# Reordering of prologue loads and ScalarE copies, routing constant added on VectorE instead of by matmul, and a token-major layout for the expert output rows

A Trainium2 kernel in raw Bass, reviewed for correctness before it was run.

## The reference

~~~python
import numpy as np
import jax
import jax.numpy as jnp
def _softmax(x, axis=-1):
    return jax.nn.softmax(x, axis=axis)
def _gelu(x):
    return jax.nn.gelu(x, approximate=True)
def _silu(x):
    return jax.nn.silu(x)
def _sigmoid(x):
    return jax.nn.sigmoid(x)
def _layernorm(x, axis=-1, eps=1e-05):
    m = jnp.mean(x, axis=axis, keepdims=True)
    v = jnp.var(x, axis=axis, keepdims=True)
    return (x - m) / jnp.sqrt(v + eps)
def _scatter_add(tgt, idx, src, axis=0):
    return tgt.at[idx].add(src)
def _segment_sum(src, seg, n):
    return jax.ops.segment_sum(src, seg, n)
kernel_name = 'mk_seq_preln_d1_jaxref_r8_62a4be'
def setup_inputs(seed: int=0):
    np.random.seed(seed)
    _w = jnp.asarray
    def _L0_attn_setup():
        import jax, jax.numpy as jnp
        import numpy as np
        import math
        NUM_BUCKETS = 32
        MAX_DISTANCE = 128
        N_HEADS = 16
        D_KV = 64
        def _relative_position_bucket(relative_position, num_buckets=NUM_BUCKETS, max_distance=MAX_DISTANCE):
            num_buckets //= 2
            relative_buckets = (relative_position > 0).astype(jnp.int32) * num_buckets
            rp = jnp.abs(relative_position)
            max_exact = num_buckets // 2
            is_small = rp < max_exact
            rp_large = max_exact + (jnp.log(jnp.maximum(rp, 1).astype(jnp.float32) / max_exact) / math.log(max_distance / max_exact) * (num_buckets - max_exact)).astype(jnp.int32)
            rp_large = jnp.minimum(rp_large, num_buckets - 1)
            return relative_buckets + jnp.where(is_small, rp, rp_large)
        def compute_bias(rel_bias, q_len, k_len):
            ctx = jnp.arange(q_len)[:, None]
            mem = jnp.arange(k_len)[None, :]
            buckets = _relative_position_bucket(mem - ctx)
            values = rel_bias[buckets]
            return jnp.transpose(values, (2, 0, 1))[None]
        key = jax.random.key(seed)
        ks = jax.random.split(key, 6)
        d_model, inner = (128, N_HEADS * D_KV)
        s = 0.02
        return {'hidden_states': jax.random.normal(ks[0], (2, 256, d_model), jnp.float32), 'Wq': jax.random.normal(ks[1], (d_model, inner), jnp.float32) * s, 'Wk': jax.random.normal(ks[2], (d_model, inner), jnp.float32) * s, 'Wv': jax.random.normal(ks[3], (d_model, inner), jnp.float32) * s, 'Wo': jax.random.normal(ks[4], (inner, d_model), jnp.float32) * s, 'rel_bias': jax.random.normal(ks[5], (NUM_BUCKETS, N_HEADS), jnp.float32) * s}
    _L0_attn_in = _L0_attn_setup()
    def _L0_ffn_setup():
        import jax, jax.numpy as jnp
        import numpy as np
        B, L, D = (4, 64, 128)
        E, TOP_K = (16, 4)
        F = 4 * D
        key = jax.random.key(seed)
        ks = jax.random.split(key, 6)
        scale = 0.02
        return {'x': jax.random.normal(ks[0], (B, L, D), jnp.float32), 'keys': jax.random.normal(ks[1], (E, D), jnp.float32), 'w1': jax.random.normal(ks[2], (E, F, D), jnp.float32) * scale, 'b1': jnp.zeros((E, F), jnp.float32), 'w2': jax.random.normal(ks[3], (E, D, F), jnp.float32) * scale, 'b2': jnp.zeros((E, D), jnp.float32), 'rw': jax.random.normal(ks[4], (E, D), jnp.float32) * scale, 'rb': jnp.zeros((E,), jnp.float32)}
    _L0_ffn_in = _L0_ffn_setup()
    _d = {'L0_attn_hidden_states': _L0_attn_in['hidden_states'], 'L0_attn_Wq': _L0_attn_in['Wq'], 'L0_attn_Wk': _L0_attn_in['Wk'], 'L0_attn_Wv': _L0_attn_in['Wv'], 'L0_attn_Wo': _L0_attn_in['Wo'], 'L0_attn_rel_bias': _L0_attn_in['rel_bias'], 'L0_ffn_keys': _L0_ffn_in['keys'], 'L0_ffn_w1': _L0_ffn_in['w1'], 'L0_ffn_b1': _L0_ffn_in['b1'], 'L0_ffn_w2': _L0_ffn_in['w2'], 'L0_ffn_b2': _L0_ffn_in['b2'], 'L0_ffn_rw': _L0_ffn_in['rw'], 'L0_ffn_rb': _L0_ffn_in['rb']}
    _x0 = _d['L0_attn_hidden_states']
    _d['L0_attn_hidden_states'] = jax.random.normal(jax.random.fold_in(jax.random.key(seed), 1), (8, 512, 128), dtype=_x0.dtype)
    del _x0
    return _d
def reference(L0_attn_hidden_states, L0_attn_Wq, L0_attn_Wk, L0_attn_Wv, L0_attn_Wo, L0_attn_rel_bias, L0_ffn_keys, L0_ffn_w1, L0_ffn_b1, L0_ffn_w2, L0_ffn_b2, L0_ffn_rw, L0_ffn_rb):
    def _L0_attn_ref(hidden_states, Wq, Wk, Wv, Wo, rel_bias):
        import jax, jax.numpy as jnp
        import numpy as np
        import math
        NUM_BUCKETS = 32
        MAX_DISTANCE = 128
        N_HEADS = 16
        D_KV = 64
        def _relative_position_bucket(relative_position, num_buckets=NUM_BUCKETS, max_distance=MAX_DISTANCE):
            num_buckets //= 2
            relative_buckets = (relative_position > 0).astype(jnp.int32) * num_buckets
            rp = jnp.abs(relative_position)
            max_exact = num_buckets // 2
            is_small = rp < max_exact
            rp_large = max_exact + (jnp.log(jnp.maximum(rp, 1).astype(jnp.float32) / max_exact) / math.log(max_distance / max_exact) * (num_buckets - max_exact)).astype(jnp.int32)
            rp_large = jnp.minimum(rp_large, num_buckets - 1)
            return relative_buckets + jnp.where(is_small, rp, rp_large)
        def compute_bias(rel_bias, q_len, k_len):
            ctx = jnp.arange(q_len)[:, None]
            mem = jnp.arange(k_len)[None, :]
            buckets = _relative_position_bucket(mem - ctx)
            values = rel_bias[buckets]
            return jnp.transpose(values, (2, 0, 1))[None]
        B, S, D = hidden_states.shape
        def split_heads(x):
            return x.reshape(B, S, N_HEADS, D_KV).transpose(0, 2, 1, 3)
        q = split_heads(hidden_states @ Wq)
        k = split_heads(hidden_states @ Wk)
        v = split_heads(hidden_states @ Wv)
        scores = jnp.einsum('bhqd,bhkd->bhqk', q, k)
        scores = scores + compute_bias(rel_bias, S, S)
        attn = jax.nn.softmax(scores, axis=-1)
        ctx = jnp.einsum('bhqk,bhkd->bhqd', attn, v)
        ctx = ctx.transpose(0, 2, 1, 3).reshape(B, S, N_HEADS * D_KV)
        return ctx @ Wo
    def _L0_ffn_ref(x, keys, w1, b1, w2, b2, rw, rb):
        import jax, jax.numpy as jnp
        import numpy as np
        B, L, D = (4, 64, 128)
        E, TOP_K = (16, 4)
        F = 4 * D
        diff = x[:, :, None, :] - keys
        dist2 = jnp.sum(diff * diff, axis=-1)
        logits = -dist2 + jnp.einsum('bld,ed->ble', x, rw) + rb
        topv, topi = jax.lax.top_k(logits, TOP_K)
        w = jax.nn.softmax(topv, axis=-1)
        hidden = jax.nn.gelu(jnp.einsum('bld,efd->blef', x, w1) + b1, approximate=False)
        exp_out = jnp.einsum('blef,edf->bled', hidden, w2) + b2
        sel = jnp.take_along_axis(exp_out, topi[..., None], axis=2)
        fused = jnp.sum(w[..., None] * sel, axis=2)
        return fused
    x = L0_attn_hidden_states
    x = x + _L0_attn_ref(_layernorm(x, axis=-1), L0_attn_Wq, L0_attn_Wk, L0_attn_Wv, L0_attn_Wo, L0_attn_rel_bias)
    x = x + _L0_ffn_ref(_layernorm(x, axis=-1), L0_ffn_keys, L0_ffn_w1, L0_ffn_b1, L0_ffn_w2, L0_ffn_b2, L0_ffn_rw, L0_ffn_rb)
    return x
_drawn_inputs = setup_inputs
def setup_inputs(seed=0):
    import zlib
    import numpy as np
    out = dict(_drawn_inputs(seed))
    spreads = {'L0_ffn_b1': (0.0, 1.648), 'L0_ffn_b2': (0.0, 0.433), 'L0_ffn_rb': (0.0, 2.0)}
    factors = {'L0_attn_Wq': 8.0,
     'L0_attn_Wk': 8.0,
     'L0_attn_Wv': 6.119,
     'L0_attn_Wo': 6.143,
     'L0_attn_rel_bias': 8.0,
     'L0_ffn_rw': 64.0,
     'L0_ffn_w1': 5.314,
     'L0_ffn_w2': 2.98}
    for name, (base, spread) in spreads.items():
        noise = np.random.default_rng([zlib.crc32(name.encode()), seed]).standard_normal(out[name].shape)
        drawn = base * np.exp(spread * noise) if base else spread * noise
        out[name] = jnp.asarray(drawn.astype(out[name].dtype))
    for name, factor in factors.items():
        out[name] = (out[name] * factor).astype(out[name].dtype)
    return out
~~~

## The kernel before

This version passed the check below.

Parts that the change does not touch are left out, as marked.

~~~python
from contextlib import ExitStack
import concourse.bass as bass
from concourse import mybir
F32 = mybir.dt.float32
F32R = mybir.dt.float32r
BF16 = mybir.dt.bfloat16
U32 = mybir.dt.uint32
I32 = mybir.dt.int32
ALU = mybir.AluOpType
ACT = mybir.ActivationFunctionType
AX = mybir.AxisListType
P = 128
DH = 64
TC = 4
TOP = 4
EPS = 1e-5
BIG = 3.0e38
def layer_kernel(nc, x, wq, wk, wv, wo, rel_bias, onehot, ident, expert_no, before_tok, region, home_row, pad,
                 block_no, upto, seg_row, par_step, experts, b2, keys_t, rw_t, rb, out):
    T, D = x.shape
    S = TC * P
    NB = T // S
    LAST = NB - 1
    NCH = T // P
    H = wq.shape[1] // DH
    NPR = H // 2
    NE = rb.shape[1]
    F = experts.shape[2] * P // (P + D + 1)
    FC = F // P
    NBUCKET = rel_bias.shape[0]
    ROLL = 2 * S
    STRIP = S + (TC - 1) * P
    NEAR = 3 * P
    FAR = (STRIP - NEAR) // 2
    VW = 2 * P
    TILES = 2 * TC
    CHUNKS = NPR * TILES
    PIECES = 4 * NPR
    BC = 2
    BLK = BC * P
    REGION = T + BLK
    UN = 8
    NBLK = (T * TOP + NE * (BLK - 1)) // BLK
    NTAB = -(-NBLK // UN) * UN
    REST = (NBLK - 1) // UN
    END = NBLK - REST * UN
    NSEG = 2 * NE
    EARLY = 4 * UN
    assert EARLY <= ((T - S) * TOP - NE * (BLK - 1)) // BLK
    PEEL = 2 * UN
    LAG = 2
    BCH = 512 // BLK
    W2, B1, B2 = F, 2 * F, 2 * F + FC
    EW = B2 + D
    CH_D = TC // 2
    SUM_D, SUM_P = TOP * CH_D, TOP
    YB = 4
    LD_EX = NE * 2 * 16
    LD_R = 11 * 16
    with ExitStack() as ctx:
        def sb(name, shape, dt=F32, stack=ctx):
            return stack.enter_context(nc.sbuf_tensor(name, shape, dt))
        def sem(name):
            return ctx.enter_context(nc.semaphore(name))
        x_all = sb("x_all", [P, NCH, D])
        idn = sb("idn", [P, P])
        minus_half = sb("minus_half", [P, TC])
        stats = sb("stats", [P, 2, TC, 6])
        moments = sb("moments", [P, 2, TC, 2])
        var_eps = sb("var_eps", [P, 2, TC])
        rstd = sb("rstd", [P, 2, TC])
        xt = sb("xt", [P, S])
        keys_sb = sb("keys_sb", [P, NE])
        rw_sb = sb("rw_sb", [P, NE])
        keys2 = sb("keys2", [P, NE])
        rk = sb("rk", [P, NE])
        lrow = sb("lrow", [1, NE])
        lconst = sb("lconst", [1, NE])
        ones = sb("ones", [P, P])
        eno = sb("eno", [P, NE])
        region_sb = sb("region_sb", [P, NE])
        carry = sb("carry", [P, NE])
        home_sb = sb("home_sb", [P, NCH, TOP])
        pad_sb = sb("pad_sb", [P, BC * (D + 1)])
        blkno_sb = sb("blkno_sb", [1, NTAB])
        upto_sb = sb("upto_sb", [1, NE, NE])
        par_at = sb("par_at", [1, NTAB], I32)
        row_at = sb("row_at", [1, NTAB], I32)
        nblk = sb("nblk", [1, NSEG])
        nblk_i = sb("nblk_i", [1, NE], I32)
# ... lines 91 to 112 left out
        PROBS = 2 * 2 * TC * S
        AHEAD = max(0, NE * EW - H * STRIP - PROBS // 2)
# ... lines 115 to 135 left out
        ctxt = sb("ctxt", [P, 2, S], stack=attn)
        stage = [probt[:, 0, 2 * n:2 * n + 2, :].rearrange("p a m -> p (a m)") for n in range(2)] + \
                [probt[:, 1, 0:2, :].rearrange("p a m -> p (a m)")]
        scratch = shared[:, AHEAD + H * STRIP:]
        onehot_sb = scratch[0:NBUCKET, 0:ROLL].rearrange("p (a m) -> p a m", a=2)
        roll_sb = scratch[0:H, ROLL:2 * ROLL].rearrange("p (a m) -> p a m", a=2)
        late = scratch[:, PROBS // 2:]
        before_sb = late[:, 0:P]
        far_sb = late[:, P:P + 2 * H].rearrange("p (a h) -> p a h", a=2)
        roll_dram = nc.dram_tensor("roll_dram", [H, ROLL], F32, kind="Internal").ap()
        xs_dram = nc.dram_tensor("xs_dram", [NE * REGION + BLK, D + 1], F32, kind="Internal").ap()
        y_dram = nc.dram_tensor("y_dram", [TOP * T, D], F32, kind="Internal").ap()
        banks = [ctx.enter_context(nc.psum_tensor(f"bank{n}", [P, 512], F32)) for n in range(8)]
        ps_prj, ps_s, ps_t, ps_c, ps_o = banks[0:2], banks[2:4], banks[4:6], banks[6], banks[7]
        ld_x0, ld_x1, ld_x, ld_c, ld_w = sem("ld_x0"), sem("ld_x1"), sem("ld_x"), sem("ld_c"), [sem(f"ld_w{n}") for n in "kqv"]
        ld_wo, roll_st, ld_strip = sem("ld_wo"), sem("roll_st"), [sem(f"ld_strip{g}") for g in range(H // TC)]
        ld_r, one_rdy, bf_rdy = sem("ld_r"), sem("one_rdy"), sem("bf_rdy")
        w_hi_rdy, w_lo_rdy = sem("w_hi_rdy"), sem("w_lo_rdy")
        roll_mm, roll_cp = sem("roll_mm"), sem("roll_cp")
        far_mm, far_cp, far_rdy, far_late = sem("far_mm"), sem("far_cp"), sem("far_rdy"), sem("far_late")
        half_rdy = sem("half_rdy")
        st_rdy, mv_rdy, ve_rdy, rstd_rdy, xn_rdy = (sem(n) for n in ("st_rdy", "mv_rdy", "ve_rdy", "rstd_rdy", "xn_rdy"))
        xt_rdy, xhi_rdy, xlo_rdy = sem("xt_rdy"), sem("xhi_rdy"), sem("xlo_rdy")
        k_rdy, q_rdy, v_rdy = sem("k_rdy"), sem("q_rdy"), sem("v_rdy")
        hi_rdy, lo_rdy, v_cp = sem("hi_rdy"), sem("lo_rdy"), sem("v_cp")
# ... lines 161 to 204 left out
        def route_act(act, n, stage_no):
            if stage_no == 0:
                act.wait_ge(xt2_rdy, n + 1)
                act.activation(xt[:], ps_c[:], ACT.Copy).then_inc(xcp_rdy, 1)
            else:
                act.wait_ge(diff_rdy, n + 1)
                act.activation(ev[:], diff[:], ACT.Exp).then_inc(ev_rdy, 1)
        def route_pe(pe, n, stage_no):
            if stage_no == 0:
                pe.wait_ge(xn2, (n + 1) * TC)
                for c in range(TC):
                    mm = pe.transpose(ps_c[:, c * P:(c + 1) * P], copies[:, c, 0, 0:D], idn[:])
                mm.then_inc(xt2_rdy, 1)
            elif stage_no == 1:
                pe.wait_ge(xcp_rdy, n + 1)
                pe.matmul(ps_c[:, 0:TC * NE], ones[0:1, :], lconst[:].unsqueeze(1).broadcast_to([1, TC, NE]),
                          start=True, stop=False, skip_group_check=True)
                for c in range(TC):
                    mm = pe.matmul(ps_c[:, c * NE:(c + 1) * NE], xt[:, c * P:(c + 1) * P], rk[:],
                                   start=False, stop=True, skip_group_check=True)
                mm.then_inc(l_rdy, 1)
            else:
                pe.wait_ge(mask_rdy, n + 1)
                pe.matmul(ps_c[:, 0:TC * NE], before_bf[:], mask[:].rearrange("p c e -> p (c e)"),
                          start=True, stop=False, skip_group_check=True)
                for c in range(TC):
                    mm = pe.matmul(ps_c[:, (c + 1) * NE:(TC + 1) * NE], ones_bf[:],
                                   mask[:, c:c + 1, :].broadcast_to([P, TC - c, NE]),
                                   start=False, stop=True, skip_group_check=True)
                mm.then_inc(rank_rdy, 1)
        SCATTERS = TC * TOP
        SENT = SCATTERS // 2 * 16
        def route_pool(pool, n, stage_no):
# ... lines 238 to 245 left out
            else:
# ... lines 247 to 258 left out
                pool.indirect_dma_start(xs_dram, bass.IndirectOffsetOnAxis(
                    ap=slot[:, c * TOP + k:c * TOP + k + 1], axis=0), copies[:, c, k % 2, :], None).then_inc(sent[k % 2], 16)
        def moments_of(dve, n, q, stage_no, st, mv, ve):
            if stage_no == 0:
                for c in range(TC):
                    dve.bn_stats(stats[:, q, c, :], x_all[:, bass.ds(n * TC + c, 1), :]).then_inc(st, 1)
            elif stage_no == 1:
                dve.wait_ge(st, (n + 1) * TC)
# ... lines 267 to 269 left out
            else:
                dve.wait_ge(mv, (n + 1) * TC)
                dve.tensor_scalar(var_eps[:, q], moments[:, q, :, 1], EPS, None, ALU.add).then_inc(ve, 1)
        def normalise(dve, n, q, to, ready, done):
            dve.wait_ge(ready, n + 1)
            for c in range(TC):
                dve.tensor_scalar(to[:, c, :], x_all[:, bass.ds(n * TC + c, 1), :], moments[:, q, c, 0:1],
                                  rstd[:, q, c:c + 1], ALU.subtract, ALU.mult).then_inc(done, 1)
        def route_dve(dve, n, stage_no):
            if stage_no == 0:
                dve.wait_ge(res_rdy, n + 1)
                dve.nop(nofuse=True)
            if stage_no < 3:
                moments_of(dve, n, 1, stage_no, st2, mv2, ve2)
            elif stage_no == 3:
                normalise(dve, n, 1, copies[:, :, 0, 0:D], rstd2, xn2)
            elif stage_no == 4:
                dve.wait_ge(l_rdy, n + 1)
                dve.tensor_copy(lg[:], ps_c[:, 0:TC * NE].rearrange("p (c e) -> p c e", e=NE)).then_inc(lg_rdy, 1)
            elif stage_no == 5:
                dve.wait_ge(lg_rdy, n + 1)
                dve.nop(nofuse=True)
                for c in range(TC):
                    dve.max(top[:, c, :], lg[:, c, :]).then_inc(top_rdy, 1)
            elif stage_no == 6:
                dve.wait_ge(top_rdy, (n + 1) * TC)
                dve.nop(nofuse=True)
                for c in range(TC):
                    dve.max_index(idx[:, c, :], top[:, c, :], lg[:, c, :]).then_inc(idx_rdy, 1)
                dve.tensor_tensor(diff[:], top[:, :, 0:TOP], top[:, :, 0:1].broadcast_to([P, TC, TOP]),
                                  ALU.subtract).then_inc(diff_rdy, 1)
            elif stage_no == 7:
                dve.wait_ge(idx_rdy, (n + 1) * TC)
                dve.tensor_copy(idxf[:], idx[:, :, 0:TOP]).then_inc(idxf_rdy, 1)
            elif stage_no == 8:
                dve.wait_ge(idxf_rdy, n + 1)
                dve.tensor_tensor(picked[:], eno[:].unsqueeze(1).unsqueeze(1).broadcast_to([P, TC, TOP, NE]),
                                  idxf[:].unsqueeze(3).broadcast_to([P, TC, TOP, NE]), ALU.is_equal).then_inc(pick_rdy, 1)
            elif stage_no == 9:
                dve.wait_ge(pick_rdy, n + 1)
                with nc.allow_low_precision(reason="zeros and ones, exact"):
                    dve.tensor_reduce(mask[:], picked[:].rearrange("p c k e -> p c e k"), AX.X, ALU.add).then_inc(mask_rdy, 1)
            elif stage_no == 10:
                dve.wait_ge(ev_rdy, n + 1)
                dve.tensor_reduce(esum[:], ev[:], AX.X, ALU.add).then_inc(es_rdy, 1)
            elif stage_no == 11:
                dve.wait_ge(es_rdy, n + 1)
# ... lines 317 to 321 left out
            elif stage_no == 13:
                dve.wait_ge(rank_rdy, n + 1)
                dve.tensor_tensor(free[:], ps_c[:, 0:TC * NE].rearrange("p (c e) -> p c e", e=NE),
                                  carry[:].unsqueeze(1).broadcast_to([P, TC, NE]), ALU.add).then_inc(free_rdy, 1)
            elif stage_no == 14:
                dve.wait_ge(free_rdy, n + 1)
                dve.tensor_tensor(carry[:], ps_c[:, TC * NE:(TC + 1) * NE], carry[:], ALU.add).then_inc(carry_rdy, 1)
                dve.wait_ge(mask_rdy, n + 1)
                dve.tensor_tensor(picked[:], picked[:], free[:].unsqueeze(2).broadcast_to([P, TC, TOP, NE]),
# ... lines 331 to 338 left out
        ROUTE_STAGES = 17
        def early_table(dve, stage_no):
# ... lines 341 to 363 left out
            elif stage_no == 4:
                dve.wait_ge(tab, 8)
                dve.tensor_scalar(par_at[:, 0:EARLY], eob[:], float(NE - 1), float(EW), ALU.min, ALU.mult).then_inc(at_rdy, 1)
                dve.tensor_tensor(past, past, jump16[:].unsqueeze(1).broadcast_to([1, EARLY, NE]), ALU.mult).then_inc(tab, 1)
            else:
                dve.wait_ge(tab, 9)
                dve.tensor_reduce(hops16[:], past, AX.X, ALU.add).then_inc(tab, 1)
                dve.wait_ge(tab, 10)
                dve.scalar_tensor_tensor(row_at[:, 0:EARLY], blkno_sb[:, 0:EARLY], float(BLK), hops16[:], ALU.mult, ALU.add)\
                    .then_inc(at_rdy, 1)
        EARLY_TABLE = {(6, 1): 0, (6, 3): 1, (6, 5): 2, (6, 7): 3, (7, 4): 4, (7, 6): 5}
        ROUTE_DVE = {(2, 1): (0,), (2, 5): (1, 2), (3, 0): (3,), (4, 2): (4,), (4, 5): (5,), (5, 0): (6, 7, 8, 9), (5, 1): (10,),
                     (5, 2): (11, 13), (5, 3): (14,), (5, 5): (12, 15), (5, 6): (16,)}
        ROUTE_PE = {(3, 2): 0, (4, 1): 1, (5, 1): 2}
        ROUTE_ACT = {(3, 3): 0, (5, 1): 1}
        ROUTE_POOL = {(2, 3): "rstd", (3, 1): "copy"}
# ... lines 380 to 383 left out
        def _(sp):
            sp.dma_start(rb_sb[:], rel_bias).then_inc(ld_c, 16)
            sp.dma_start(onehot_sb, onehot.rearrange("n (a m) -> n a m", a=2)).then_inc(ld_c, 16)
            sp.dma_start(x_all[:, 0:TC, :], x[0:S].rearrange("(n p) d -> p n d", p=P)).then_inc(ld_x0, 16)
            sp.dma_start(idn[:], ident).then_inc(ld_c, 16)
            for n, w in enumerate((wk, wq, wv)):
                sp.dma_start(stage[n], w).then_inc(ld_w[n], 16)
            sp.wait_ge(roll_cp, 2)
            sp.dma_start(roll_dram.rearrange("h (a m) -> h a m", a=2), roll_sb).then_inc(roll_st, 16)
            sp.wait_ge(roll_st, 16)
            def swap(b, i):
                for hh in range(2):
                    sp.wait_ge(lo_rdy, b * PIECES + 4 * i + 2 * hh + 1)
                    sp.dma_start(k_sw[0:DH, i % 2, hh].bitcast(F32), k_st[DH:P, i % 2, hh].bitcast(F32))\
                        .then_inc(ksw_rdy[hh], 16)
                    sp.dma_start(k_sw[DH:P, i % 2, hh].bitcast(F32), k_st[0:DH, i % 2, hh].bitcast(F32))\
                        .then_inc(ksw_rdy[hh], 16)
            def load_strips(g):
                sp.dma_start(strips[:, g * TC:(g + 1) * TC, FAR:FAR + NEAR],
                             bass.AP(roll_dram.tensor, g * TC * ROLL + FAR, [[1, P], [ROLL, TC], [1, NEAR]]))\
                    .then_inc(ld_strip[g], 16)
            def load_expert(e):
                sp.dma_start(params[:, e * EW:e * EW + B2], experts[e]).then_inc(ld_ex, 16)
                sp.dma_start(params[:, e * EW + B2:(e + 1) * EW], b2[e:e + 1, :].broadcast_to([P, D])).then_inc(ld_ex, 16)
            load_strips(0)
            sp.dma_start(x_all[:, TC:2 * TC, :], x[S:2 * S].rearrange("(n p) d -> p n d", p=P)).then_inc(ld_x1, 16)
            for to, src in ((keys_sb, keys_t), (rw_sb, rw_t), (lrow, rb), (eno, expert_no), (before_sb, before_tok),
                            (region_sb, region), (carry, region), (home_sb, home_row.rearrange("p (n k) -> p n k", k=TOP)),
                            (pad_sb, pad), (blkno_sb, block_no),
                            (upto_sb, upto.rearrange("o (a b) -> o a b", a=NSEG)[:, 0:NE, 0:NE])):
                sp.dma_start(to[:], src).then_inc(ld_r, 16)
            swap(0, 0)
            for g in range(1, H // TC):
                load_strips(g)
            swap(0, 1)
            sp.dma_start(wo_sb[:], wo.rearrange("(n p) d -> p n d", p=P)).then_inc(ld_wo, 16)
            for n in range(2, NB):
                sp.dma_start(x_all[:, n * TC:(n + 1) * TC, :],
                             x[n * S:(n + 1) * S].rearrange("(n p) d -> p n d", p=P)).then_inc(ld_x, 16)
            for i in range(2, NPR):
                swap(0, i)
            with sp.Fori(1, LAST) as b:
                for i in range(NPR):
                    swap(b, i)
            free_to = [AHEAD + 2 * STRIP * (i + 1) for i in range(NPR)] + [AHEAD + H * STRIP + PROBS // 2]
            e = 0
            for i in range(NPR + 3):
                if i < NPR:
                    swap(LAST, i)
                if i >= 2:
                    if i - 2 < NPR:
                        sp.wait_ge(neg_rdy, LAST * CHUNKS + (i - 1) * TILES)
                    else:
                        sp.wait_ge(t_rdy, LAST * CHUNKS + (NPR - 1) * TILES)
# ... lines 438 to 441 left out
        def _(pool):
            pool.memset(minus_half[:], -0.5).then_inc(half_rdy, 1)
            pool.memset(ones[:], 1.0).then_inc(one_rdy, 1)
            pool.memset(ones_bf[:], 1.0).then_inc(one_rdy, 1)
            pool.wait_ge(half_rdy, 1)
# ... lines 447 to 464 left out
            rsqrt(0)
            pool.wait_ge(far_cp, 1)
            for a in range(2):
                pool.tensor_copy(far_strips(a, H // 2, H), far_bias(a, H // 2, H)).then_inc(far_late, 1)
# ... lines 469 to 471 left out
        def _(act):
# ... lines 473 to 475 left out
            def split_hi(b, i, m):
                src, dst, hh = pair_piece(i, m)
                nb, ni = next_pair(b, i)
                act.wait_ge(q_rdy if m % 2 else k_rdy, nb * NPR + ni + 1)
                act.activation(dst[0:DH, ni % 2, hh, :], src[DH * hh:DH * hh + DH, :], ACT.Copy).then_inc(hi_rdy, 1)
            def values(b, i):
                act.wait_ge(v_rdy, b * NPR + i + 1)
                act.activation(v_sb[:, i // 2 % 2, 2 * (i % 2):2 * (i % 2) + 2, :].rearrange("p c d -> p (c d)"), bank_v(i)[:],
                               ACT.Copy).then_inc(v_cp, 1)
            def exps(b, i, n):
                act.wait_ge(neg_rdy, b * CHUNKS + TILES * i + n + 1)
                act.activation(prob[:, i % 2, n // TC, n % TC, :], neg[:, n % 2, :], ACT.Exp,
                               bias=nmax[:, n:n + 1], scale=-1.0, accum_out=rsum[:, n:n + 1]).then_inc(exp_rdy, 1)
            def weights_t(b, i, hh, j):
                act.wait_ge(t_rdy, b * CHUNKS + TILES * i + TC * hh + j + 1)
                act.activation(probt[:, hh, j, :], ps_t[j % 2][:], ACT.Copy).then_inc(pt_act, 1)
            def context(b, i):
                act.wait_ge(c_rdy, b * NPR + i + 1)
                act.activation(ctxt[:, i % 2, ::-1], ps_c[:], ACT.Copy).then_inc(c_cp, 1)
            HI = {2: 0, 3: 1, 5: 2, 6: 3}
            HI_LATE = {3: 0, 4: 1, 5: 2, 6: 3}
# ... lines 497 to 506 left out
                        values(b, i)
                    if (i, n) in ROUTE_ACT and exists(b - 1):
                        route_act(act, b - 1, ROUTE_ACT[i, n])
                    if n in hi and not is_last(b, i):
                        split_hi(b, i, hi[n])
                    exps(b, i, n)
            def drain():
                context(LAST, NPR - 2)
                for hh in range(2):
                    weights_t(LAST, NPR - 1, hh, 1)
                    weights_t(LAST, NPR - 1, hh, 3)
                context(LAST, NPR - 1)
            for a in range(2):
                act.wait_ge(roll_mm, a + 1)
                act.activation(roll_sb[:, a, :], ps_s[a][0:H, :], ACT.Copy).then_inc(roll_cp, 1)
            act.wait_ge(far_mm, 1)
            act.activation(far_sb, ps_t[0][:, 0:2 * H].rearrange("p (a h) -> p a h", a=2), ACT.Copy).then_inc(far_cp, 1)
            for n in range(3):
                act.wait_ge(ld_w[n], 16)
                act.activation(w_hi[n], stage[n], ACT.Copy).then_inc(w_hi_rdy, 1)
                if n == 0:
                    tokens_hi(0)
            act.wait_ge(far_cp, 1)
            act.activation(far_strips(0, 0, H // 2), far_bias(0, 0, H // 2), ACT.Copy).then_inc(far_rdy, 1)
            for m in range(4):
                split_hi(-1, NPR - 1, m)
            run_steps(act, step, drain)
        @block.vector
        def _(dve):
            def tokens_lo(n):
                dve.wait_ge(xhi_rdy, n + 1)
                dve.tensor_tensor(xnt_lo[:], ps_c[:], xnt_hi[:].bitcast(F32), ALU.subtract).then_inc(xlo_rdy, 1)
            def split_lo(b, i, m):
                src, dst, hh = pair_piece(i, m)
                nb, ni = next_pair(b, i)
                dve.wait_ge(hi_rdy, nb * PIECES + 4 * ni + m + 1)
                dve.tensor_tensor(dst[DH:P, ni % 2, hh, :], src[DH * hh:DH * hh + DH, :],
                                  dst[0:DH, ni % 2, hh, :].bitcast(F32), ALU.subtract).then_inc(lo_rdy, 1)
            def scores(b, i, n):
                m = TILES * i + n
# ... lines 547 to 557 left out
                dve.tensor_tensor_reduce(neg[:, n % 2, :], ps_s[n % 2][:],
                                         strips[:, 2 * i + n // TC, shift:shift + S],
                                         -1.0, BIG, ALU.add, ALU.min, nmax[:, n:n + 1]).then_inc(neg_rdy, 1)
            def reciprocal(b, i, n):
                dve.wait_ge(exp_rdy, b * CHUNKS + TILES * i + n + 2)
                dve.reciprocal(rinv[:, n:n + 2], rsum[:, n:n + 2]).then_inc(rinv_rdy, 1)
            def weights_t(b, i, hh, j):
                dve.wait_ge(t_rdy, b * CHUNKS + TILES * i + TC * hh + j + 1)
                dve.tensor_copy(probt[:, hh, j, :], ps_t[j % 2][:]).then_inc(pt_dve, 1)
            def residual(b):
                dve.wait_ge(o_rdy, (b + 1) * NPR)
                dve.tensor_tensor(x_all[:, bass.ds(b * TC, TC), :], ps_o[:].rearrange("p (c d) -> p c d", c=TC),
                                  x_all[:, bass.ds(b * TC, TC), :], ALU.add).then_inc(res_rdy, 1)
            LO = {3: (0,), 4: (1,), 6: (2,), 7: (3,)}
            LO_LATE = {4: (0,), 5: (1,), 6: (2,), 7: (3,)}
            NEXT = {(0, 5): 0, (1, 5): 1, (2, 4): 2}
            CONSTANTS = {(0, 7): 0, (2, 3): 1}
            def routing_constants(part):
                if part == 0:
                    dve.wait_ge(ld_r, LD_R)
                    dve.tensor_copy(before_bf[:], before_sb).then_inc(bf_rdy, 1)
                    dve.tensor_tensor(keys2[:], keys_sb[:], keys_sb[:], ALU.mult).then_inc(k2_rdy, 1)
                    dve.scalar_tensor_tensor(rk[:], keys_sb[:], 2.0, rw_sb[:], ALU.mult, ALU.add).then_inc(rk_rdy, 1)
                else:
                    dve.wait_ge(kk_rdy, 1)
                    dve.tensor_tensor(lconst[:], lrow[:], ps_c[0:1, 0:NE], ALU.subtract).then_inc(lc_rdy, 1)
            def step(b, i):
                lo = LO_LATE if i == NPR - 1 else LO
                for n in range(TILES):
                    scores(b, i, n)
                    if n == 0 and i == 2 and exists(b - 1):
                        residual(b - 1)
                    if n == 0 and exists(before(b, i, 1)[0]):
                        reciprocal(*before(b, i, 1), TILES - 2)
                    if n in (2, 4, 6):
                        reciprocal(b, i, n - 2)
                    if i == NPR - 2 and n == 5 and not ends(b):
                        normalise(dve, b + 1, 0, xn, rstd_rdy, xn_rdy)
                    if i == NPR - 1 and n == 1 and not ends(b):
                        tokens_lo(b + 1)
                    if isinstance(b, int) and b == 0:
# ... lines 599 to 602 left out
                        if (i, n) == (NPR - 1, 0):
                            dve.wait_ge(ld_x, 16 * (NB - 2))
                    if (i, n) in NEXT and not ends(b):
                        moments_of(dve, b + 1, 0, NEXT[i, n], st_rdy, mv_rdy, ve_rdy)
# ... lines 607 to 638 left out
        def _(pe):
# ... lines 640 to 662 left out
            def scores(b, i, n):
# ... lines 664 to 670 left out
                pe.matmul(ps_s[n % 2][:], q, k_st[:, i % 2, n // TC, :], start=True, stop=False)
                pe.matmul(ps_s[n % 2][:], q, k_sw[:, i % 2, n // TC, :], start=False, stop=True).then_inc(s_rdy, 1)
            def weights_t(b, i, hh, j):
                m = TILES * i + TC * hh + j
                if j == 0:
                    pe.wait_ge(norm_rdy, b * CHUNKS + TILES * i + TC * (hh + 1))
                if not (isinstance(b, int) and b * CHUNKS + m < 2):
                    pe.wait_ge(pt_act if j % 2 else pt_dve, b * (CHUNKS // 2) + m // 2)
                for c in range(TC):
                    mm = pe.transpose(ps_t[j % 2][:, c * P:(c + 1) * P], prob[:, i % 2, hh, c, j * P:(j + 1) * P], idn[:])
                mm.then_inc(t_rdy, 1)
            def weigh(b, i, j):
                if j == 0:
                    pe.wait_ge(v_cp, b * NPR + i - i % 2 + 2)
                    if not (isinstance(b, int) and b == 0 and i == 0):
                        pe.wait_ge(c_cp, b * NPR + i)
                pe.wait_ge(pt_act if j % 2 else pt_dve, b * (CHUNKS // 2) + TC * i + 2 + j // 2 + 1)
                for hh in range(2):
                    col = (i % 2) * P + DH * hh
                    mm = pe.matmul(ps_c[DH * hh:DH * hh + DH, :], v_sb[:, i // 2 % 2, j, col:col + DH],
                                   probt[:, hh, j, :], start=(j == 0), stop=(j == TC - 1))
                if j == TC - 1:
                    mm.then_inc(c_rdy, 1)
            def project_out(b, i, c):
                if c == 0:
# ... lines 696 to 698 left out
                mm = pe.matmul(ps_o[:, c * P:(c + 1) * P], ctxt[:, i % 2, c * P:(c + 1) * P], wo_sb[:, i, :],
                               start=(i == 0 and c == 0), stop=(i == NPR - 1), skip_group_check=True)
                if c == TC - 1:
                    mm.then_inc(o_rdy, 1)
            def step(b, i):
                one, two = before(b, i, 1), before(b, i, 2)
                late = i == NPR - 1
                for n in range(TILES):
                    if isinstance(b, int) and b == 0 and (i, n) == (2, 2):
                        pe.wait_ge(one_rdy, 2)
                        pe.wait_ge(k2_rdy, 1)
                        pe.wait_ge(c_cp, 1)
                        pe.matmul(ps_c[0:1, 0:NE], ones[:, 0:1], keys2[:], start=True, stop=True).then_inc(kk_rdy, 1)
                    if isinstance(b, int) and b == 0 and (i, n) == (2, TC):
                        pe.wait_ge(ld_wo, 16)
                        pe.wait_ge(rk_rdy, 1)
                        pe.wait_ge(lc_rdy, 1)
                        pe.wait_ge(bf_rdy, 1)
                    if n + 1 < TILES:
                        scores(b, i, n + 1)
                    elif not is_last(b, i):
                        scores(*next_pair(b, i), 0)
                    if n == 0:
                        pe.wait_ge(lo_rdy, b * PIECES + 4 * i + 3)
                        project_v(i)
# ... lines 724 to 742 left out
                    if n == TC and exists(b - 1):
                        if i == 3:
                            pe.wait_ge(xcp_rdy, b)
                        if i == 4:
                            pe.wait_ge(lg_rdy, b)
                        if i == 5:
                            pe.wait_ge(carry_rdy, b)
# ... lines 750 to 848 left out
        TAIL_PE = {1: 0, 2: 1, 4: 2}
        TAIL_ACT = {1: 0, 3: 1}
        TAIL_DVE = {2: (4, 5, 6), 3: (7, 8, 9), 4: (10, 11, 13, 14), 5: (12, 15, 16)}
        TAIL_POOL = {m: (2 * m - 4, 2 * m - 3) for m in range(2, 2 + SCATTERS // 2)}
        TAIL_TABLE = {6 + n: n for n in range(8)}
        PADS = 12
        block = ctx.enter_context(nc.Block())
        @block.sync
        def _(sp):
            def load_table():
                sp.dma_start(xs_dram[NE * REGION:NE * REGION + BLK, :].rearrange("(p c) d -> p (c d)", c=BC), pad_sb[:])\
                    .then_inc(ld_pad, 16)
                for to, src in ((upto_all, upto.rearrange("o (a b) -> o a b", a=NSEG)), (seg_sb, seg_row), (step_sb, par_step)):
                    sp.dma_start(to[:], src).then_inc(ld_tab, 16)
            ends_at = [sp.alloc_register(f"end{e}") for e in range(4)]
            rows = [sp.alloc_register(f"row{j}") for j in range(LAG + UN)]
# ... lines 865 to 882 left out
            def rest():
                sp.wait_ge(at_rdy, 4)
                sp.wait_ge(ld_pad, 16)
                for parity in range(2):
                    sp.wait_ge(sent[parity], NB * SENT)
                sp.wait_ge(pads_sent, NE * 16)
            sp.wait_ge(at_rdy, 2)
            for parity in range(2):
                sp.wait_ge(sent[parity], LAST * SENT)
            run_blocks(sp, step, lambda: None, rows, row_at, rest)
            for j in range(UN):
                sp.wait_ge(y_sent[j], BC * 16 * (REST + (1 if j < END else 0)))
            def fetch(n):
                for k in range(TOP):
                    sp.dma_start(yk[:, n % YB, k], y_dram[k * T + n * S:k * T + (n + 1) * S, :]
                                 .rearrange("(c p) d -> p c d", p=P)).then_inc(ld_y[n % YB][k], 16)
            for n in range(YB):
                fetch(n)
            for n in range(NB):
                sp.wait_ge(sum_d, (n + 1) * SUM_D)
                sp.wait_ge(sum_p, (n + 1) * SUM_P)
                sp.dma_start(out[n * S:(n + 1) * S, :].rearrange("(n p) d -> p n d", p=P),
                             x_all[:, n * TC:(n + 1) * TC, :]).then_inc(st_out, 16)
                if n + YB < NB:
                    fetch(n + YB)
            sp.wait_ge(st_out, 16 * NB)
        @block.gpsimd
        def _(pool):
            route_pool(pool, LAST, "rstd")
            route_pool(pool, LAST, "copy")
            def step(m, j):
# ... lines 914 to 916 left out
                for c in range(BC):
                    pool.indirect_dma_start(y_dram, bass.IndirectOffsetOnAxis(ap=home[:, j, c:c + 1], axis=0), yb[:, j, c, :],
                                            None, bounds_check=TOP * T - 1, oob_is_err=False).then_inc(y_sent[j], 16)
                if isinstance(m, int):
                    for q in TAIL_POOL.get(m, ()):
                        route_pool(pool, LAST, q)
            run_blocks(pool, step, lambda: None)
            for n in range(NB):
                here = x_all[:, n * TC + CH_D:(n + 1) * TC, :]
                for k in range(TOP):
                    pool.wait_ge(weighed, (n * TOP + k + 1) * (TC - CH_D))
                    if k:
                        pool.wait_ge(sum_p, n * SUM_P + k)
                    pool.tensor_tensor(here, here, yk[:, n % YB, k, CH_D:TC, :], ALU.add).then_inc(sum_p, 1)
        @block.scalar
        def _(act):
# ... lines 933 to 936 left out
            def turned_hi(m, q):
                act.wait_ge(xbt_rdy, m + 1)
                act.activation(xbt_hi[:, q % 2, :], ps_xt[:, 0:BLK], ACT.Copy).then_inc(xbhi_rdy, 1)
            def weights_hi(m, q):
                w = act.snap(at[LAG + q], min_val=0, max_val=(NE - 1) * EW)
# ... lines 942 to 1065 left out
        def _(pe):
# ... lines 1067 to 1090 left out
            def second(m, q):
# ... lines 1092 to 1095 left out
                for c in range(BC):
                    for f in range(FC):
                        mm = pe.matmul(ps_y[:, c * D:(c + 1) * D], act_h[:, q % 2, f, c * P:(c + 1) * P],
                                       params[:, bass.ds(w + (W2 + f * D), D)], start=(f == 0), stop=(f == FC - 1))
                mm.then_inc(y_mm, 1)
            def step(m, j):
                turn(m, j)
                if isinstance(m, int) and m in TAIL_PE:
                    if TAIL_PE[m] == 2:
                        pe.wait_ge(lg_rdy, NB)
                    route_pe(pe, LAST, TAIL_PE[m])
                if starts(m, 1):
# ... lines 1108 to 1115 left out
_INS = ["x", "wq", "wk", "wv", "wo", "rel_bias", "onehot", "ident", "expert_no", "before_tok", "region", "home_row", "pad",
         "block_no", "upto", "seg_row", "par_step", "experts", "b2", "keys_t", "rw_t", "rb"]
def kernel(**inputs):
# ... lines 1119 to 1124 left out
    B, S, D = hs.shape
    NBUCKET, H = a["L0_attn_rel_bias"].shape
    E, F, _ = a["L0_ffn_w1"].shape
    f32 = np.float32
    off = np.arange(-(S - 1), S + 1)
    half = NBUCKET // 2
    exact = half // 2
    dist = np.abs(off)
    far = exact + (np.log(np.maximum(dist, 1).astype(f32) / f32(exact)) / f32(math.log(128 / exact))
                   * f32(half - exact)).astype(np.int32)
    bucket = np.where(off > 0, half, 0) + np.where(dist < exact, dist, np.minimum(far, half - 1))
    onehot = (np.arange(NBUCKET)[:, None] == bucket[None, :]).astype(f32)
    tok = np.arange(128, dtype=f32)
    home_row = (tok[:, None, None] + 128 * np.arange(B * S // 128, dtype=f32)[:, None]
                + B * S * np.arange(4, dtype=f32)).reshape(128, -1)
    pad = np.zeros((128, 2, D + 1), f32)
    pad[:, :, D] = 4 * B * S
    arrays = {
        "x": hs.reshape(B * S, D),
        "wq": a["L0_attn_Wq"], "wk": a["L0_attn_Wk"], "wv": a["L0_attn_Wv"], "wo": a["L0_attn_Wo"],
        "rel_bias": a["L0_attn_rel_bias"], "onehot": onehot, "ident": np.eye(128, dtype=f32),
        "expert_no": np.tile(np.arange(E, dtype=f32), (128, 1)),
        "before_tok": np.triu(np.ones((128, 128), f32), 1), "region": np.tile(np.arange(E, dtype=f32) * (B * S + 256), (128, 1)),
        "home_row": home_row, "pad": pad.reshape(128, -1), "block_no": np.arange(B * S * 4 // 256 + E, dtype=f32)[None],
        "upto": np.tril(np.ones((2 * E, 2 * E), f32)).reshape(1, -1),
        "seg_row": np.append(np.tile(np.arange(E, dtype=f32), 2), f32(E))[None] * (B * S + 256),
        "par_step": np.tile(np.append(np.ones(E - 1, f32), f32(1 - E)), 2)[None] * (F * 2 * D // 128 + F // 128 + D),
# ... lines 1152 to 1160 left out
    args = [nc.dram_tensor(f"in_{k}", arrays[k].shape, mybir.dt.from_np(arrays[k].dtype), kind="ExternalInput").ap()
            for k in _INS]
    res = nc.dram_tensor("out_0", (B * S, D), F32, kind="ExternalOutput").ap()
# ... lines 1164 to 1167 left out
~~~

## The change

The change shortens the start of the kernel. ScalarE splits the first two weights and the first tokens before the bias-roll copies, and the sync queue issues the first key swap before the bulk loads and spreads the strip and token loads between later swaps. The per-expert routing constant is now held on all 128 partitions. A full-width ones matmul computes it once, and VectorE adds it while evacuating the logits, which removes the seed matmul for each batch. Expert outputs are stored so that one partition's four chunks for a given `k` are contiguous in DRAM, so each fetch reads long runs.

~~~diff
--- before.py
+++ after.py
@@ -73,10 +73,10 @@
         keys_sb = sb("keys_sb", [P, NE])
         rw_sb = sb("rw_sb", [P, NE])
         keys2 = sb("keys2", [P, NE])
         rk = sb("rk", [P, NE])
-        lrow = sb("lrow", [1, NE])
-        lconst = sb("lconst", [1, NE])
+        lrow = sb("lrow", [P, NE])
+        lconst = sb("lconst", [P, NE])
         ones = sb("ones", [P, P])
         eno = sb("eno", [P, NE])
         region_sb = sb("region_sb", [P, NE])
         carry = sb("carry", [P, NE])
@@ -144,8 +144,9 @@
         far_sb = late[:, P:P + 2 * H].rearrange("p (a h) -> p a h", a=2)
         roll_dram = nc.dram_tensor("roll_dram", [H, ROLL], F32, kind="Internal").ap()
         xs_dram = nc.dram_tensor("xs_dram", [NE * REGION + BLK, D + 1], F32, kind="Internal").ap()
         y_dram = nc.dram_tensor("y_dram", [TOP * T, D], F32, kind="Internal").ap()
+        y_rows = y_dram.rearrange("(n p k c) d -> n p k c d", p=P, k=TOP, c=TC)
         banks = [ctx.enter_context(nc.psum_tensor(f"bank{n}", [P, 512], F32)) for n in range(8)]
         ps_prj, ps_s, ps_t, ps_c, ps_o = banks[0:2], banks[2:4], banks[4:6], banks[6], banks[7]
         ld_x0, ld_x1, ld_x, ld_c, ld_w = sem("ld_x0"), sem("ld_x1"), sem("ld_x"), sem("ld_c"), [sem(f"ld_w{n}") for n in "kqv"]
         ld_wo, roll_st, ld_strip = sem("ld_wo"), sem("roll_st"), [sem(f"ld_strip{g}") for g in range(H // TC)]
@@ -216,13 +217,10 @@
                     mm = pe.transpose(ps_c[:, c * P:(c + 1) * P], copies[:, c, 0, 0:D], idn[:])
                 mm.then_inc(xt2_rdy, 1)
             elif stage_no == 1:
                 pe.wait_ge(xcp_rdy, n + 1)
-                pe.matmul(ps_c[:, 0:TC * NE], ones[0:1, :], lconst[:].unsqueeze(1).broadcast_to([1, TC, NE]),
-                          start=True, stop=False, skip_group_check=True)
                 for c in range(TC):
-                    mm = pe.matmul(ps_c[:, c * NE:(c + 1) * NE], xt[:, c * P:(c + 1) * P], rk[:],
-                                   start=False, stop=True, skip_group_check=True)
+                    mm = pe.matmul(ps_c[:, c * NE:(c + 1) * NE], xt[:, c * P:(c + 1) * P], rk[:], start=True, stop=True)
                 mm.then_inc(l_rdy, 1)
             else:
                 pe.wait_ge(mask_rdy, n + 1)
                 pe.matmul(ps_c[:, 0:TC * NE], before_bf[:], mask[:].rearrange("p c e -> p (c e)"),
@@ -284,9 +282,10 @@
             elif stage_no == 3:
                 normalise(dve, n, 1, copies[:, :, 0, 0:D], rstd2, xn2)
             elif stage_no == 4:
                 dve.wait_ge(l_rdy, n + 1)
-                dve.tensor_copy(lg[:], ps_c[:, 0:TC * NE].rearrange("p (c e) -> p c e", e=NE)).then_inc(lg_rdy, 1)
+                dve.tensor_tensor(lg[:], ps_c[:, 0:TC * NE].rearrange("p (c e) -> p c e", e=NE),
+                                  lconst[:].unsqueeze(1).broadcast_to([P, TC, NE]), ALU.add).then_inc(lg_rdy, 1)
             elif stage_no == 5:
                 dve.wait_ge(lg_rdy, n + 1)
                 dve.nop(nofuse=True)
                 for c in range(TC):
@@ -405,24 +404,26 @@
             def load_expert(e):
                 sp.dma_start(params[:, e * EW:e * EW + B2], experts[e]).then_inc(ld_ex, 16)
                 sp.dma_start(params[:, e * EW + B2:(e + 1) * EW], b2[e:e + 1, :].broadcast_to([P, D])).then_inc(ld_ex, 16)
             load_strips(0)
+            swap(0, 0)
             sp.dma_start(x_all[:, TC:2 * TC, :], x[S:2 * S].rearrange("(n p) d -> p n d", p=P)).then_inc(ld_x1, 16)
-            for to, src in ((keys_sb, keys_t), (rw_sb, rw_t), (lrow, rb), (eno, expert_no), (before_sb, before_tok),
+            for to, src in ((keys_sb, keys_t), (rw_sb, rw_t), (lrow, rb.broadcast_to([P, NE])), (eno, expert_no), (before_sb, before_tok),
                             (region_sb, region), (carry, region), (home_sb, home_row.rearrange("p (n k) -> p n k", k=TOP)),
                             (pad_sb, pad), (blkno_sb, block_no),
                             (upto_sb, upto.rearrange("o (a b) -> o a b", a=NSEG)[:, 0:NE, 0:NE])):
                 sp.dma_start(to[:], src).then_inc(ld_r, 16)
-            swap(0, 0)
-            for g in range(1, H // TC):
-                load_strips(g)
             swap(0, 1)
+            load_strips(1)
             sp.dma_start(wo_sb[:], wo.rearrange("(n p) d -> p n d", p=P)).then_inc(ld_wo, 16)
-            for n in range(2, NB):
-                sp.dma_start(x_all[:, n * TC:(n + 1) * TC, :],
-                             x[n * S:(n + 1) * S].rearrange("(n p) d -> p n d", p=P)).then_inc(ld_x, 16)
             for i in range(2, NPR):
                 swap(0, i)
+                if i <= H // TC - 1:
+                    load_strips(i)
+                else:
+                    for n in range(2 * (i - H // TC) + 2, min(2 * (i - H // TC) + 4, NB)):
+                        sp.dma_start(x_all[:, n * TC:(n + 1) * TC, :],
+                                     x[n * S:(n + 1) * S].rearrange("(n p) d -> p n d", p=P)).then_inc(ld_x, 16)
             with sp.Fori(1, LAST) as b:
                 for i in range(NPR):
                     swap(b, i)
             free_to = [AHEAD + 2 * STRIP * (i + 1) for i in range(NPR)] + [AHEAD + H * STRIP + PROBS // 2]
@@ -515,18 +516,20 @@
                 for hh in range(2):
                     weights_t(LAST, NPR - 1, hh, 1)
                     weights_t(LAST, NPR - 1, hh, 3)
                 context(LAST, NPR - 1)
+            def weights_hi(n):
+                act.wait_ge(ld_w[n], 16)
+                act.activation(w_hi[n], stage[n], ACT.Copy).then_inc(w_hi_rdy, 1)
+            weights_hi(0)
+            weights_hi(1)
+            act.wait_ge(far_mm, 1)
+            act.activation(far_sb, ps_t[0][:, 0:2 * H].rearrange("p (a h) -> p a h", a=2), ACT.Copy).then_inc(far_cp, 1)
+            tokens_hi(0)
             for a in range(2):
                 act.wait_ge(roll_mm, a + 1)
                 act.activation(roll_sb[:, a, :], ps_s[a][0:H, :], ACT.Copy).then_inc(roll_cp, 1)
-            act.wait_ge(far_mm, 1)
-            act.activation(far_sb, ps_t[0][:, 0:2 * H].rearrange("p (a h) -> p a h", a=2), ACT.Copy).then_inc(far_cp, 1)
-            for n in range(3):
-                act.wait_ge(ld_w[n], 16)
-                act.activation(w_hi[n], stage[n], ACT.Copy).then_inc(w_hi_rdy, 1)
-                if n == 0:
-                    tokens_hi(0)
+            weights_hi(2)
             act.wait_ge(far_cp, 1)
             act.activation(far_strips(0, 0, H // 2), far_bias(0, 0, H // 2), ACT.Copy).then_inc(far_rdy, 1)
             for m in range(4):
                 split_hi(-1, NPR - 1, m)
@@ -579,9 +582,9 @@
                     dve.tensor_tensor(keys2[:], keys_sb[:], keys_sb[:], ALU.mult).then_inc(k2_rdy, 1)
                     dve.scalar_tensor_tensor(rk[:], keys_sb[:], 2.0, rw_sb[:], ALU.mult, ALU.add).then_inc(rk_rdy, 1)
                 else:
                     dve.wait_ge(kk_rdy, 1)
-                    dve.tensor_tensor(lconst[:], lrow[:], ps_c[0:1, 0:NE], ALU.subtract).then_inc(lc_rdy, 1)
+                    dve.tensor_tensor(lconst[:], lrow[:], ps_c[:, 0:NE], ALU.subtract).then_inc(lc_rdy, 1)
             def step(b, i):
                 lo = LO_LATE if i == NPR - 1 else LO
                 for n in range(TILES):
                     scores(b, i, n)
@@ -707,9 +710,9 @@
                     if isinstance(b, int) and b == 0 and (i, n) == (2, 2):
                         pe.wait_ge(one_rdy, 2)
                         pe.wait_ge(k2_rdy, 1)
                         pe.wait_ge(c_cp, 1)
-                        pe.matmul(ps_c[0:1, 0:NE], ones[:, 0:1], keys2[:], start=True, stop=True).then_inc(kk_rdy, 1)
+                        pe.matmul(ps_c[:, 0:NE], ones[:], keys2[:], start=True, stop=True).then_inc(kk_rdy, 1)
                     if isinstance(b, int) and b == 0 and (i, n) == (2, TC):
                         pe.wait_ge(ld_wo, 16)
                         pe.wait_ge(rk_rdy, 1)
                         pe.wait_ge(lc_rdy, 1)
@@ -893,10 +896,9 @@
             for j in range(UN):
                 sp.wait_ge(y_sent[j], BC * 16 * (REST + (1 if j < END else 0)))
             def fetch(n):
                 for k in range(TOP):
-                    sp.dma_start(yk[:, n % YB, k], y_dram[k * T + n * S:k * T + (n + 1) * S, :]
-                                 .rearrange("(c p) d -> p c d", p=P)).then_inc(ld_y[n % YB][k], 16)
+                    sp.dma_start(yk[:, n % YB, k], y_rows[n, :, k]).then_inc(ld_y[n % YB][k], 16)
             for n in range(YB):
                 fetch(n)
             for n in range(NB):
                 sp.wait_ge(sum_d, (n + 1) * SUM_D)
@@ -1133,11 +1135,11 @@
     far = exact + (np.log(np.maximum(dist, 1).astype(f32) / f32(exact)) / f32(math.log(128 / exact))
                    * f32(half - exact)).astype(np.int32)
     bucket = np.where(off > 0, half, 0) + np.where(dist < exact, dist, np.minimum(far, half - 1))
     onehot = (np.arange(NBUCKET)[:, None] == bucket[None, :]).astype(f32)
-    tok = np.arange(128, dtype=f32)
-    home_row = (tok[:, None, None] + 128 * np.arange(B * S // 128, dtype=f32)[:, None]
-                + B * S * np.arange(4, dtype=f32)).reshape(128, -1)
+    batch, chunk = np.divmod(np.arange(B * S // 128), 4)
+    home_row = (((batch[:, None] * 128 + np.arange(128)[:, None, None]) * 4 + np.arange(4)) * 4 + chunk[:, None])
+    home_row = home_row.astype(f32).reshape(128, -1)
     pad = np.zeros((128, 2, D + 1), f32)
     pad[:, :, D] = 4 * B * S
     arrays = {
         "x": hs.reshape(B * S, D),
~~~

## The check

The check is the build for the chip, then a run in the instruction-level simulator with its race detector on. The run must end, and the outputs must be finite and agree with the reference within bounds. The ways it can end:

A. it passes
B. a data race: two accesses to the same memory (SBUF, PSUM or DRAM) that nothing orders, a PSUM bank conflict among them
C. a semaphore race: a wait that different increments can meet, or an increment or clear that is not ordered with a wait and can change what the wait sees
D. deadlock or hang: instructions wait on each other for ever, whether the build finds the cycle, the simulator stops, or the run times out
E. NaN or inf turns up in an output or on the way
F. wrong values: finite, but they differ from the reference by more than the check allows
G. a read of memory that was never written or still holds another tile's data, or an access out of bounds
H. the build refuses the kernel: no space, an operand or instruction that the hardware rules do not allow, or a check of the builder such as low-precision accumulation
I. the chip stops the program with an error

## The review, before the run

**Sync-queue order (deadlock).**
- `swap(0, 0)` now precedes the `ld_x1` and `ld_r` loads. It waits for `lo_rdy` 1 and 3, which come from the prologue split of pair 0.
- The first visible `ld_r` wait is in `routing_constants(0)` at (0,7), after that split.
- `swap(0, 1)` needs `lo_rdy` 5 and 7. `LO` reaches 7 at (0,6), before (0,7), so there is no cycle.
- `load_strips(1)` and `wo` follow that swap and are needed from pair 2 and at (2,4).
- Strips 2 and 3 follow `swap(0, 2)` and `swap(0, 3)`, whose last waits, 11 and 15, are met at (1,6) and (2,6). Pairs 4 and 6 use them. The DVE strip waits are not shown, but there is one semaphore per group, which fits one wait per group.

**Load counts.**
- With NB=8, i=4,5,6 load batches 2–3, 4–5 and 6–7, and i=7 loads none. That is six DMAs, or 96, which equals `16 * (NB - 2)`.
- The last pair is issued after `lo_rdy` 27, reached at (5,6). DVE waits at (7,0).
- `ld_r` still has eleven loads.

**ScalarE prologue.**
- `weights_hi` waits only for loads issued before the sync queue's first wait.
- `far_mm` and the token transposes would have to depend on `roll_cp` to deadlock. Roll, far and token results use different banks (`ps_s`, `ps_t[0]`, `ps_c`), so nothing calls for that wait. The PE prologue itself is not shown.
- The roll copies still precede `split_hi`. The first scores into `ps_s` therefore remain behind them through `hi_rdy`, `lo_rdy` and the swap.
- `w_hi_rdy` still rises in order 0, 1, 2.

**Aliased scratch.** `before_sb` lies in the odd half of `prob`. Its DMA is later, but DVE still waits for `ld_r` and copies it at (0,7), before the `neg_rdy` that lets `exps` write pair 1. The roll and one-hot areas are still released through `roll_st` and `ld_strip[0]`.

**Constant matmul in `ps_c`.**
- It now covers all partitions. `pe.wait_ge(c_cp, 1)` clears the previous context read. PE waits for `lc_rdy` at (2,4) before going on.
- The old one-partition output already overlapped the context columns, so the same protection was needed before.
- `ones` transposed times `keys2` gives the sum of squared keys on every partition.
- `rb.broadcast_to([P, NE])` follows the existing `b2` load. The Bass allocator reserves every partition anyway, so space is unchanged.

**Logits.**
- Four `start=True, stop=True` matmuls write disjoint columns. Per the Trainium skill's PSUM page, `first_mm` clears written bits over the bank and not the data, so finished neighbours survive. `second` already uses one bank this way.
- Each group closes at once, so `skip_group_check` is not needed.
- DVE adds one PSUM operand and one SBUF operand, within that page's limit of one PSUM input.

**`lconst` read-after-write on VectorE.** The writer raises `lc_rdy`, PE waits for it in batch 0, and every later `l_rdy` comes from PE after that wait. Stage 4 waits for `l_rdy`. `carry` appears to use the same indirect ordering through PE between batches. `lg_rdy` still protects the bank.

**Layout of `y_dram`.**
- Host row: `((batch*128+p)*4+k)*4+chunk`. Device view: `(n p k c)`. The two agree.
- 8·128·4·4 = 16384 rows, each written once. The padding row 16384 still exceeds the bound of 16383 and is dropped.
- All indices are exact in fp32. `y_rows[n, :, k]` is [128,4,128], matching `yk[:, n % YB, k]`.
- The `y_sent` waits before the fetch are unchanged.

**Numerics.** Adding the constant after the fp32 product changes only rounding order. A top-four swap would need a nearly exact tie.

**Least trusted.** The moved ScalarE prologue deserves the least trust, because the PE and DVE prologues and the strip waits are not visible. Next is the indirect ordering of `lconst`.

A 85%, B 5%, C 1%, D 4%, E 1%, F 2%, G 1%, H 1%, I 0%.
Forecast: A.

## The result

The version passed the check.

## Which parts matter

Each of these was run through the same check:

- the change without its part at lines 220 to 288 (from `pe.matmul(ps_c[:, 0:TC * NE], ones[0:1, :], lconst[:].unsqueeze(1).bro`) of the kernel before: was refused by the build ("ValueError: Cannot broadcast partition dimension for SBTensorHandle or PSumTensorHandle /   line 785, in _: run_steps(pe, step, drain) /   line 196, in run_steps: step(b, i)")
- the change without its part at lines 519 to 528 (from `for a in range(2):`) of the kernel before: passed the check
- the change without its part at lines 583 to 711 (from `dve.tensor_tensor(lconst[:], lrow[:], ps_c[0:1, 0:NE], ALU.subtract).t`) of the kernel before: was refused by the build ("AssertionError: tensor_tensor partition size mismatch: AP[0] has 128 partitions, AP[2] has 1 partitions /   line 640, in _: run_steps(dve, step, drain) /   line 193, in run_steps: step(0, i)")

## Why

The run passed, so the check found no open hazard in this build and simulation. The lines below show what closes those that can be read in the printed code.

**Sync queue against VectorE.** Each moved load must be issued before the work that makes `lo_rdy` needs it.
- With `H // TC` = 4, `load_strips(2)` follows `swap(0, 2)`, whose last wait is `lo_rdy` 11. `LO` gives that value at (1,6), and group 2 first serves pair 4.
- `load_strips(3)` follows a wait for 15, met at (2,6), and serves pair 6.
- Had group 2 been issued after `swap(0, 5)`, a cycle would follow, given a VectorE wait for the group at its first use (that wait is not printed). VectorE reads group 2 in the scores of pair 4 and makes `lo_rdy` 23 later in that step. The sync queue would wait for 23 before loading group 2 (not run).
- Batches 2 to 7 load at i = 4, 5 and 6, two DMAs each. Six times 16 is 96, which `dve.wait_ge(ld_x, 16 * (NB - 2))` asks for at (7,0). The last pair follows `lo_rdy` 27, met at (5,6). One DMA fewer would leave that wait unmet for ever (not run).

**The routing constant.** Its width changed in three linked places: the tile `lconst`, the matmul and subtraction that fill it, and the logits code that uses it. The left-out runs show that they go together.
- The old seed matmul with the wide tile was refused: "Cannot broadcast partition dimension".
- The old one-partition subtraction with the wide tile was refused: "tensor_tensor partition size mismatch: AP[0] has 128 partitions, AP[2] has 1 partitions".

`ones[:]` as the stationary operand puts the column sum of `keys2` on every partition. `rb.broadcast_to([P, NE])` fills `lrow` to match.

**Order on `lconst`.** VectorE both writes and reads it. The writer raises `lc_rdy`. PE waits for `lc_rdy` at (2, TC) of batch 0 and raises each `l_rdy` after that. Stage 4 starts with `dve.wait_ge(l_rdy, n + 1)`, so the write is ordered through PE.

**Bank `ps_c`.** The wider constant matmul stays behind `pe.wait_ge(c_cp, 1)`, and the `lc_rdy` wait holds PE until VectorE has read the result. In stage 1 each matmul now has `start=True, stop=True`. The Trainium skill's PSUM page says that a starting matmul clears the written bits of the bank and not the data, so finished columns keep their values. Leaving `start=False` after dropping the seed would depend on bits left by earlier work in that bank, such as the token transposes (not run).

**Rows of `y_dram`.** The host computes `((batch*128 + p)*4 + k)*4 + chunk`, and the device view is `(n p k c)`. These are the same order. The 8·128·4·4 = 16384 rows are each named once, and all are exact in fp32. The padding row 16384 lies past `bounds_check=TOP * T - 1`, so it is still dropped. Changing only the host formula or only `fetch` would give finite sums over the wrong rows (not run).

**ScalarE prologue.** The change without this reordering also passed, so both orders pass this check. The moved copies wait on `ld_w`, `far_mm`, `xt_rdy` and `roll_mm`. The roll copies still come before `split_hi` on the same engine, and the first scores into `ps_s` stand behind that.

The evidence does not isolate the sync-queue reordering or the row layout, since no run leaves either out. The PE prologue, the VectorE waits for the strips and the conversion of `home` to an index are among the lines left out, so they rest on the pass alone.

## On a chip

The moved loads, the moved copies and the longer contiguous reads of `y_rows` look meant to save time, and the pass does not say whether they do on a chip. No timing is shown, so this rests on nothing shown.

## The review in hindsight

The forecast was right. Three steps decided it. The review counted `lo_rdy` against each moved load with real step numbers. It traced `lconst` from `lc_rdy` through PE to `l_rdy` instead of trusting same-engine order. It also compared the host row formula with the `(n p k c)` view and checked that all 16384 rows are covered.

It placed the least trust in the ScalarE prologue. The run without that part passed too, so that place passed the check in either order. This is no error in the reasoning, since the PE side could not be read there.

The review treated the width of the constant as a matter of correct values and space. It did not say that the tile, its producer and its user had to change together. The two refused builds show that coupling, and the line `broadcast_to([1, TC, NE])` against a tile of P partitions shows it before any run.

## What to carry to other kernels

When a one-partition constant becomes a full-width tile, check the tile, its producer and every use together; two runs with one of these left behind were refused by the build. When an in-order queue is reordered, write beside each moved load the semaphore value it now stands behind and the step that makes that value, and check that neither this step nor anything it waits for needs the load. In PSUM, closed start-and-stop groups may share a bank in disjoint columns, because a start clears the written bits and not the data. A read of that bank by another engine must still be ordered against every matmul into it that shares a 32-partition quadrant with the read.
